# Eight-bank rotation for the forward transform of x1, and a new split of the second layernorm's tile normalisation between the scalar and vector engines

A Trainium2 kernel in raw Bass, reviewed for correctness before it was run.

## The reference

~~~python
import numpy as np
import jax
import jax.numpy as jnp
def _softmax(x, axis=-1):
    return jax.nn.softmax(x, axis=axis)
def _gelu(x):
    return jax.nn.gelu(x, approximate=True)
def _silu(x):
    return jax.nn.silu(x)
def _sigmoid(x):
    return jax.nn.sigmoid(x)
def _layernorm(x, axis=-1, eps=1e-05):
    m = jnp.mean(x, axis=axis, keepdims=True)
    v = jnp.var(x, axis=axis, keepdims=True)
    return (x - m) / jnp.sqrt(v + eps)
def _scatter_add(tgt, idx, src, axis=0):
    return tgt.at[idx].add(src)
def _segment_sum(src, seg, n):
    return jax.ops.segment_sum(src, seg, n)
kernel_name = 'mk_decoder_postln_d1_seqx_r4_4f0264'
def setup_inputs(seed: int=0):
    np.random.seed(seed)
    _w = jnp.asarray
    def _rec_inputs():
        import jax
        import jax.numpy as jnp
        _rk = jax.random.key(seed)
        x = 7.22e-05 + 1 * jax.random.normal(jax.random.fold_in(_rk, 1), (1, 2048, 256), jnp.float32)
        _lenS = 2048 - jax.random.randint(jax.random.fold_in(_rk, 7), (1,), 0, max(1, 2048 // 4) + 1, jnp.int32)
        _lenS2 = 1601 - jax.random.randint(jax.random.fold_in(_rk, 8), (1,), 0, max(1, 1601 // 4) + 1, jnp.int32)
        _ctx_1024P = jax.random.normal(jax.random.fold_in(_rk, 11), (1, 16, 256), jnp.float32)
        _ctx_1024c = jax.random.dirichlet(jax.random.fold_in(_rk, 511), 0.3 * jnp.ones((16,), jnp.float32), (1, 1601))
        _ctx_1024t = jnp.einsum('bsk,bkd->bsd', _ctx_1024c, _ctx_1024P)
        _ctx_1024t = _ctx_1024t * jax.lax.rsqrt(jnp.mean(jnp.square(_ctx_1024t)) + 1e-12) * 0.953939
        ctx_1024 = 4.13588e-05 + 0.999923 * (_ctx_1024t + 0.3 * jax.random.normal(jax.random.fold_in(_rk, 611), (1, 1601, 256), jnp.float32))
        return (x, ctx_1024)
    x, ctx_1024 = _rec_inputs()
    def _L0_attn_setup():
        import jax, jax.numpy as jnp
        import numpy as np
        EMBED_DIM = 256
        NUM_HEADS = 16
        HEAD_DIM = EMBED_DIM // NUM_HEADS
        key = jax.random.key(seed)
        k1, k2, k3 = jax.random.split(key, 3)
        inputs = jax.random.normal(k1, (4, 512, EMBED_DIM), dtype=jnp.float32)
        rotation_params = jax.random.normal(k2, (NUM_HEADS, HEAD_DIM), dtype=jnp.float32)
        entangle_params = jax.random.normal(k3, (NUM_HEADS, HEAD_DIM), dtype=jnp.float32)
        return {'inputs': inputs, 'rotation_params': rotation_params, 'entangle_params': entangle_params}
    _L0_attn_all = _L0_attn_setup()
    _L0_attn_in = {k: v for k, v in _L0_attn_all.items() if k in ('rotation_params', 'entangle_params')}
    del _L0_attn_all
    def _L0_xattn_setup():
        import math
        import jax, jax.numpy as jnp
        import numpy as np
        H = 16
        D_MODEL = 256
        DK = D_MODEL // H
        K_FACTOR = 2
        def _time_delay_agg_inference(v, corr):
            B, _, _, L = v.shape
            top_k = min(int(K_FACTOR * math.log(L)), L)
            mean_value = jnp.mean(corr, axis=(1, 2))
            weights, delay = jax.lax.top_k(mean_value, top_k)
            tmp_corr = jax.nn.softmax(weights, axis=-1)
            idx = (delay[:, :, None] + jnp.arange(L)) % L
            gathered = jnp.take_along_axis(v[:, None], idx[:, :, None, None, :], axis=-1)
            return jnp.einsum('bk,bkhdl->bhdl', tmp_corr, gathered)
        key = jax.random.key(seed)
        ks = jax.random.split(key, 11)
        B, L, D = (4, 512, D_MODEL)
        s = 1.0 / math.sqrt(D)
        return {'queries': jax.random.normal(ks[0], (B, L, D), jnp.float32), 'keys': jax.random.normal(ks[1], (B, L, D), jnp.float32), 'values': jax.random.normal(ks[2], (B, L, D), jnp.float32), 'Wq': jax.random.normal(ks[3], (D, H * DK), jnp.float32) * s, 'bq': jnp.zeros((H * DK,), jnp.float32), 'Wk': jax.random.normal(ks[4], (D, H * DK), jnp.float32) * s, 'bk': jnp.zeros((H * DK,), jnp.float32), 'Wv': jax.random.normal(ks[5], (D, H * DK), jnp.float32) * s, 'bv': jnp.zeros((H * DK,), jnp.float32), 'Wo': jax.random.normal(ks[6], (H * DK, D), jnp.float32) * s, 'bo': jnp.zeros((D,), jnp.float32)}
    _L0_xattn_all = _L0_xattn_setup()
    _L0_xattn_in = {k: v for k, v in _L0_xattn_all.items() if k in ('Wq', 'bq', 'Wk', 'bk', 'Wv', 'bv', 'Wo', 'bo')}
    del _L0_xattn_all
    def _L0_ffn_setup():
        import jax, jax.numpy as jnp
        import numpy as np
        B, S, IN, OUT = (4, 2048, 256, 256)
        EPS = 1e-06
        def _xla_quantized_matmul(x2d, weight_q, weight_scale):
            amax = jnp.max(jnp.abs(x2d), axis=-1, keepdims=True)
            x_scale = jnp.maximum(amax, EPS) / 127.0
            x_q = jnp.clip(jnp.round(x2d / x_scale), -128, 127).astype(jnp.int8)
            acc = jax.lax.dot_general(x_q, weight_q, (((1,), (1,)), ((), ())), preferred_element_type=jnp.int32)
            return acc.astype(jnp.float32) * x_scale * weight_scale[None, :]
        key = jax.random.key(seed)
        k1, k2, k3, k4 = jax.random.split(key, 4)
        x = jax.random.normal(k1, (B, S, IN), dtype=jnp.float32)
        weight_q = jax.random.randint(k2, (OUT, IN), -128, 128, dtype=jnp.int32).astype(jnp.int8)
        weight_scale = jax.random.uniform(k3, (OUT,), dtype=jnp.float32, minval=0.001, maxval=0.01)
        bias = jax.random.normal(k4, (OUT,), dtype=jnp.float32) * 0.01
        return {'x': x, 'weight_q': weight_q, 'weight_scale': weight_scale, 'bias': bias}
    _L0_ffn_all = _L0_ffn_setup()
    _L0_ffn_in = {k: v for k, v in _L0_ffn_all.items() if k in ('weight_q', 'weight_scale', 'bias')}
    del _L0_ffn_all
    return {'x': x, 'ctx_1024': ctx_1024, 'L0_attn_rotation_params': _L0_attn_in['rotation_params'], 'L0_attn_entangle_params': _L0_attn_in['entangle_params'], 'L0_xattn_Wq': _L0_xattn_in['Wq'], 'L0_xattn_bq': _L0_xattn_in['bq'], 'L0_xattn_Wk': _L0_xattn_in['Wk'], 'L0_xattn_bk': _L0_xattn_in['bk'], 'L0_xattn_Wv': _L0_xattn_in['Wv'], 'L0_xattn_bv': _L0_xattn_in['bv'], 'L0_xattn_Wo': _L0_xattn_in['Wo'], 'L0_xattn_bo': _L0_xattn_in['bo'], 'L0_ffn_weight_q': _L0_ffn_in['weight_q'], 'L0_ffn_weight_scale': _L0_ffn_in['weight_scale'], 'L0_ffn_bias': _L0_ffn_in['bias']}
def reference(x, ctx_1024, L0_attn_rotation_params, L0_attn_entangle_params, L0_xattn_Wq, L0_xattn_bq, L0_xattn_Wk, L0_xattn_bk, L0_xattn_Wv, L0_xattn_bv, L0_xattn_Wo, L0_xattn_bo, L0_ffn_weight_q, L0_ffn_weight_scale, L0_ffn_bias):
    import jax
    import jax.numpy as jnp
    def _L0_attn_ref(inputs, rotation_params, entangle_params):
        import jax, jax.numpy as jnp
        import numpy as np
        EMBED_DIM = 256
        NUM_HEADS = 16
        HEAD_DIM = EMBED_DIM // NUM_HEADS
        B, T, _ = inputs.shape
        x = inputs.reshape(B, T, NUM_HEADS, HEAD_DIM).transpose(0, 2, 1, 3)
        q = x * rotation_params[None, :, None, :]
        k = x * entangle_params[None, :, None, :]
        v = x
        scale = 1.0 / np.sqrt(HEAD_DIM).astype(np.float32)
        attn_scores = jnp.einsum('bhid,bhjd->bhij', q, k) * scale
        attn_weights = jax.nn.softmax(attn_scores, axis=-1)
        out = jnp.einsum('bhij,bhjd->bhid', attn_weights, v)
        out = out.transpose(0, 2, 1, 3).reshape(B, T, EMBED_DIM)
        return out
    def _L0_xattn_ref(queries, keys, values, Wq, bq, Wk, bk, Wv, bv, Wo, bo):
        import math
        import jax, jax.numpy as jnp
        import numpy as np
        H = 16
        D_MODEL = 256
        DK = D_MODEL // H
        K_FACTOR = 2
        def _time_delay_agg_inference(v, corr):
            B, _, _, L = v.shape
            top_k = min(int(K_FACTOR * math.log(L)), L)
            mean_value = jnp.mean(corr, axis=(1, 2))
            weights, delay = jax.lax.top_k(mean_value, top_k)
            tmp_corr = jax.nn.softmax(weights, axis=-1)
            idx = (delay[:, :, None] + jnp.arange(L)) % L
            gathered = jnp.take_along_axis(v[:, None], idx[:, :, None, None, :], axis=-1)
            return jnp.einsum('bk,bkhdl->bhdl', tmp_corr, gathered)
        B, Lq, _ = queries.shape
        Lk = keys.shape[1]
        q = (queries @ Wq + bq).reshape(B, Lq, H, DK)
        k = (keys @ Wk + bk).reshape(B, Lk, H, DK)
        v = (values @ Wv + bv).reshape(B, Lk, H, DK)
        if Lq > Lk:
            pad = ((0, 0), (0, Lq - Lk), (0, 0), (0, 0))
            k = jnp.pad(k, pad)
            v = jnp.pad(v, pad)
        else:
            k = k[:, :Lq]
            v = v[:, :Lq]
        qt = jnp.transpose(q, (0, 2, 3, 1))
        kt = jnp.transpose(k, (0, 2, 3, 1))
        vt = jnp.transpose(v, (0, 2, 3, 1))
        qf = jnp.fft.rfft(qt)
        kf = jnp.fft.rfft(kt)
        c = qf.real * kf.real + 1j * -(qf.imag * kf.imag)
        corr = jnp.fft.irfft(c, n=Lq).astype(qt.dtype)
        agg = _time_delay_agg_inference(vt, corr)
        out = jnp.transpose(agg, (0, 3, 1, 2)).reshape(B, Lq, H * DK)
        return out @ Wo + bo
    def _L0_ffn_ref(x, weight_q, weight_scale, bias):
        import jax, jax.numpy as jnp
        import numpy as np
        B, S, IN, OUT = (4, 2048, 256, 256)
        EPS = 1e-06
        def _xla_quantized_matmul(x2d, weight_q, weight_scale):
            amax = jnp.max(jnp.abs(x2d), axis=-1, keepdims=True)
            x_scale = jnp.maximum(amax, EPS) / 127.0
            x_q = jnp.clip(jnp.round(x2d / x_scale), -128, 127).astype(jnp.int8)
            acc = jax.lax.dot_general(x_q, weight_q, (((1,), (1,)), ((), ())), preferred_element_type=jnp.int32)
            return acc.astype(jnp.float32) * x_scale * weight_scale[None, :]
        orig_shape = x.shape
        x2d = x.reshape(-1, orig_shape[-1])
        out = _xla_quantized_matmul(x2d, weight_q, weight_scale)
        out = out.reshape(*orig_shape[:-1], out.shape[-1])
        out = out + bias
        return out
    x = _layernorm(x + _L0_attn_ref(x, L0_attn_rotation_params, L0_attn_entangle_params), axis=-1)
    x = _layernorm(x + _L0_xattn_ref(x, ctx_1024, ctx_1024, L0_xattn_Wq, L0_xattn_bq, L0_xattn_Wk, L0_xattn_bk, L0_xattn_Wv, L0_xattn_bv, L0_xattn_Wo, L0_xattn_bo), axis=-1)
    x = _layernorm(x + _L0_ffn_ref(x, L0_ffn_weight_q, L0_ffn_weight_scale, L0_ffn_bias), axis=-1)
    return x
_drawn_inputs = setup_inputs
def setup_inputs(seed=0):
    import zlib
    import numpy as np
    out = dict(_drawn_inputs(seed))
    spreads = {'L0_xattn_bq': (0.0, 2.0),
     'L0_xattn_bk': (0.0, 0.1),
     'L0_xattn_bv': (0.0, 0.1),
     'L0_xattn_bo': (0.0, 0.1)}
    factors = {'L0_ffn_bias': 44.124}
    for name, (base, spread) in spreads.items():
        noise = np.random.default_rng([zlib.crc32(name.encode()), seed]).standard_normal(out[name].shape)
        drawn = base * np.exp(spread * noise) if base else spread * noise
        out[name] = jnp.asarray(drawn.astype(out[name].dtype))
    for name, factor in factors.items():
        out[name] = (out[name] * factor).astype(out[name].dtype)
    return out
~~~

## The kernel before

This version passed the check below.

Parts that the change does not touch are left out, as marked.

~~~python
from contextlib import ExitStack
import math
import numpy as np
import concourse.bass as bass
from concourse import mybir
P = 128
F32 = mybir.dt.float32
BF16 = mybir.dt.bfloat16
I32 = mybir.dt.int32
ALU = mybir.AluOpType
ACT = mybir.ActivationFunctionType
AX = mybir.AxisListType
L, D, H, DH = 2048, 256, 16, 16
NT = L // P
LC = 1601
NCT = (LC + P - 1) // P
CT = D // P
ROWS = 6 * DH
KROWS = ROWS + 3
RING = 4
LOOPS = 3
UNITS = 16
AHEAD = 20
CHUNK = 512
NF = 9
EPS = 1e-5
TOPK = int(2 * math.log(L))
NEG = -3.0e38
ROUND = 1.5 * 2.0 ** 23
C1, S1, R2 = math.cos(math.pi / 8), math.sin(math.pi / 8), math.sqrt(0.5)
K_PARTS = [(0, 3, 0), (48, 2, 0), (80, 1, 0)]
Q_PARTS = [(0, 1, 0), (16, 1, 0), (32, 1, 0), (48, 1, 1), (64, 1, 1), (80, 1, 2)]
LOADS = len(K_PARTS) + len(Q_PARTS)
def tables():
    f1 = np.arange(NF)
    a, b = np.arange(P), np.arange(P)
    ang = 2 * np.pi * ((a[:, None, None] * (f1[None, :, None] + 16 * b[None, None, :])) % L) / L
# ... lines 38 to 56 left out
def decoder_layer(nc, A, out):
    ctx = ExitStack()
    base = (nc.sbuf_base + 31) // 32 * 32
    KB = 1024
# ... lines 61 to 64 left out
    O_X, O_Y, O_KV, O_KQ = 0, 16 * KB, 32 * KB, 64 * KB
    O_SP, O_P, O_OSB, O_V = 88 * KB, 120 * KB, 136 * KB, 140 * KB
# ... lines 67 to 85 left out
    ab = sb(O_OSB, [P, CT, 2 * D])
    x_sb = sb(O_X, [P, NT, D])
    y_sb = x_sb
    o_ring = [O_KQ, O_KQ + 8 * KB, O_KQ + 16 * KB, O_Y]
# ... lines 90 to 92 left out
    o_sb = [sb(O_OSB + 2 * KB * n, [P, CHUNK]) for n in range(2)]
    v_ring = [sb(O_Y + 8 * KB + 2 * KB * b, [P, NT, 32]) for b in range(RING)]
    kv = sb(O_KV, [P, NT, 2 * D])
    kvy = sb(O_SP, [P, 16, 2 * D])
    tab_fwd = sb(O_T1, [P, NF, 3, P])
    tab_inv = sb(O_T2, [P, NF, 2, P])
    mid = Region(O_FR, O_FR + 16 * KB)
    attn = [sb(O_V + KB * b, [P, NT, DH]) for b in range(RING)]
    bo_b, ws_b, fb_b = mid([P, D]), mid([P, D]), mid([P, D])
    wffn_words, wffn = mid([P, CT, 2 * D], I32), mid([P, CT, D], BF16)
    w16, e16 = mid([18, 16]), mid([16, 18])
    c_tiles, w_tiles = mid([16, P]), mid([16, P])
    sign, rj, ri, hh, hf = mid([P, 2]), mid([P, NF, 4]), mid([P, NF, 2]), mid([P, NF, 4]), mid([P, NF, 3])
    u_sb, uT, by_cos, by_sin = mid([P, 18]), mid([18, P]), mid([P, NF, 2]), mid([P, NF, 2])
    nbias = mid([P, NT])
    mv, rstd, expo = mid([P, NT, 2]), mid([P, NT]), mid([P, NT])
    stats = mid([P, NT, 2, 6])
    amax, xscale, xinv = mid([P, NT]), mid([P, NT]), mid([P, NT])
    top, wsum, wrec, nmax = mid([1, 16]), mid([1, 1]), mid([1, 1]), mid([1, 1])
    wrec_b = mid([P, 1])
# ... lines 113 to 117 left out
    ones_row = small([1, P])
    mx, negm, mrest = small([P, 2, NT, 2]), small([P, NT]), small([P, NT])
    msplit, mT, recip = small([P, 8, NT], BF16), small([3 * NT, P], BF16), small([P, 2, 4, 4])
    csum, gvec, bb, extra = small([P, CT]), small([P, CT]), small([1, 1]), small([1, 1])
    assert base + O_S + 5 * KB + 700 <= 212863
    x1 = sb(O_X, [P, NT, D])
    spec = sb(O_KV, [P, NF, 5, D])
    gtab = sb(O_KV + 46 * KB, [P, NF, 2, P])
    y1 = sb(O_P, [P, 16, D])
    scr1 = sb(O_Y, [P, 16, D])
# ... lines 128 to 131 left out
    c_big = sb(O_OSB, [P, 8, D])
    z = sb(O_SP, [P, NF, 2, D])
    zs_a, zs_b = sb(O_SP + 18 * KB, [P, 14, D]), sb(O_X, [P, 16, D])
    x2 = sb(O_Y, [P, NT, D])
    x2b = sb(O_KV, [P, NT, D])
    TILE_OF = [0, 8] + [t for n in range(1, 8) for t in (n, 16 - n)]
    GROUPS = 4
    xq = sb(O_KV + 16 * KB, [P, 4, D])
    xqc = sb(O_KV + 20 * KB, [P, 4, D])
    xqb = sb(O_KV + 24 * KB, [P, NT, D], BF16)
    xqT = sb(O_KV + 32 * KB, [P, NT, D], BF16)
    y3 = sb(O_SP, [P, NT, D])
    x3 = sb(O_X, [P, NT, D])
    ps = ctx.enter_context(nc.psum_tensor("ps", [P, 8, CHUNK], F32))
    mx_ps = [ps[:, 0:2, :], ps[:, 2:4, :]]
    def ex_bank(c, wide):
        return ps[:, c - 2 if wide and c >= 2 else 4 + c % 2, :]
    o_ps = [ps[:, 6 + n, :] for n in range(2)]
    out_t = [ps[:, 6 + n, 0:NT * 17].rearrange("p (s c d) -> p s c d", s=4, d=17) for n in range(2)]
    mt_ps = [ps[:, 6 + n, 384:448].bitcast(BF16) for n in range(2)]
    ks = nc.dram_tensor("k_parts", [3, D, L], BF16, kind="Internal").ap()
    qs = nc.dram_tensor("q_parts", [3, D, L], BF16, kind="Internal").ap()
    sems = {}
    def S(name):
        if name not in sems:
            sems[name] = ctx.enter_context(nc.semaphore(name))
        return sems[name]
    HALF = L // 2
    PIECES = [(0, 0, slice(0, HALF)), (1, 0, slice(0, HALF)), (0, 0, slice(HALF, L)), (1, 0, slice(HALF, L)),
              (0, 1, slice(0, L)), (1, 1, slice(0, L))]
    CTX_BANKS = (4, 5, 7)
# ... lines 163 to 165 left out
    SLOT_R = {0: 0, 8: 1, 4: 2, 2: 4, 6: 5, 1: 8, 7: 9, 3: 10, 5: 11}
    SLOT_I = {4: 3, 2: 6, 6: 7, 1: 12, 7: 13, 3: 14, 5: 15}
    X_ORDER = [0, 8, 4, 1, 7, 3, 5, 2, 6]
    F_ORDER = [0, 8, 4, 2, 6, 1, 7, 3, 5]
    slot = [zs_a[:, n, :] for n in range(14)] + [zs_b[:, n, :] for n in range(16)]
    F1, F2, G1, G3, SA1, SA2, SB1, SB2 = slot[22:30]
    O = {4: c_big[:, 4, :], 1: y1[:, 4, :], 2: y1[:, 5, :], 3: y1[:, 6, :], 5: y1[:, 7, :], 6: y1[:, 8, :], 7: y1[:, 9, :]}
    SD = c_big[:, 5, :]
# ... lines 174 to 183 left out
    def _(sp):
# ... lines 185 to 248 left out
        stores = 0
        for k in range(GROUPS):
            sp.wait_ge(S("x3_ready"), min(4 * k + 4, NT - 2))
            if k == GROUPS - 1:
                sp.wait_ge(S("x3_last"), 2)
            tiles = sorted(TILE_OF[4 * k:4 * k + 4])
# ... lines 255 to 261 left out
    def _(pe):
# ... lines 263 to 307 left out
        def exponents(b, c, j, e, wide):
            if not wide or (j == 0 and c < 2):
                pe.wait_ge(S("probs_ready"), e + 1)
            elif j == 0:
                pe.wait_ge(S("mx_free"), 2 * H * UNITS + 2)
            else:
# ... lines 314 to 368 left out
                    scores(it, n + 1, 2)
                    scores(it, n + 1, 3)
                if j == 13 and (not last or hb + 1 < count):
                    pe.wait_ge(S("attn_ready"), h)
                    turn_maxima(h + 1, (hb + 1) % 2)
                if not last or g < count * UNITS:
                    mb, tile, use = g // UNITS % RING, g % UNITS, (it * (RING * UNITS) + g) * 2
                    if tile == 0:
                        nth = it + g // UNITS // RING + (1 if mb else 0)
                        pe.wait_ge(kq_loaded[mb], nth * (16 * LOADS))
                    maxima(mb, 0, tile, use)
                    maxima(mb, 1, tile, use + 1)
                if j == UNITS - 1:
                    turn_out(h, hb % 2)
        for c in range(4):
            scores(0, 0, c)
        with pe.Fori(0, LOOPS) as it:
            heads(it, RING, False)
        heads(LOOPS, H - LOOPS * RING, True)
        def forward(src, cols, f, re, im):
            yr = src[:, SLOT_R[f], cols]
            odd = f not in (0, 8)
            pe.matmul(re, tab_fwd[:, f, 0, :], yr, start=True, stop=not odd)
            if odd:
                pe.matmul(re, tab_fwd[:, f, 2, :], src[:, SLOT_I[f], cols], start=False, stop=True)
            last = pe.matmul(im, tab_fwd[:, f, 1, :], yr, start=True, stop=not odd)
            if odd:
                last = pe.matmul(im, tab_fwd[:, f, 0, :], src[:, SLOT_I[f], cols], start=False, stop=True)
            return last
        pe.wait_ge(S("tabs_in"), 32)
        pe.wait_ge(S("kvy_ready"), 1)
        pe.wait_ge(S("mx_free"), 2 * H * UNITS + 2)
        pe.wait_ge(S("csum_ready"), CT)
        for c in range(CT):
            last = pe.matmul(ps[0:1, 3, 0:1], csum[:, c:c + 1], gvec[:, c:c + 1], start=(c == 0), stop=(c == CT - 1))
        last.then_inc(S("fold_ps"), 1)
        for n, f in enumerate(X_ORDER):
            if n == 3:
                pe.wait_ge(S("fold_sb"), 7)
            if n >= 4:
                pe.wait_ge(S("kf_sb"), n - 3)
            forward(kvy, slice(0, D), f, ps[:, n % 4, 0:D], ps[:, n % 4, D:2 * D]).then_inc(S("kf_ps"), 1)
        pe.wait_ge(S("probs_ready"), H * 64 + 2)
        pe.wait_ge(S("attn_ready"), H)
        for n, f in enumerate(X_ORDER):
            if f == 0:
                pe.wait_ge(S("y1_first"), 1)
            elif f == 4:
                pe.wait_ge(S("y1_four"), 1)
            elif f == 1:
                pe.wait_ge(S("y1_odd"), 1)
            elif f == 2:
                pe.wait_ge(S("y1_two"), 1)
            if n >= 4:
                pe.wait_ge(S("prod_done"), 2 * (n - 3))
            b = 4 + n % 4
            forward(y1, slice(0, D), f, ps[:, b, 0:D], ps[:, b, D:2 * D]).then_inc(S("x1f_ps"), 1)
        pe.wait_ge(S("rj_ready"), 4)
        o = ps[:, 0, 0:18].rearrange("p (f m) -> p f m", m=2)
        pe.matmul(o, tab_inv[:, 0, 0, :], rj[:, :, 0:2], start=True, stop=False)
        pe.matmul(o, tab_inv[:, 0, 1, :], rj[:, :, 2:4], start=False, stop=True).then_inc(S("u_ps"), 1)
        pe.wait_ge(S("u_sb"), 1)
        pe.transpose(ps[0:18, 1, 0:P], u_sb[:, :], ident[:, :]).then_inc(S("u_ps"), 1)
        pe.wait_ge(S("u_sb"), 2)
        pe.matmul(ps[0:16, 2, 0:P], w16[:, :], uT[:, :], start=True, stop=True).then_inc(S("corr_ps"), 1)
        for n, f in enumerate(F_ORDER):
            b = 3 + n % 4
            if n >= 4:
                pe.wait_ge(S("vf_sb"), 2 * (n - 3))
            forward(kvy, slice(D, 2 * D), f, ps[:, b, 0:D], ps[:, b, D:2 * D]).then_inc(S("vf_ps"), 1)
        pe.wait_ge(S("wrec_ready"), 1)
        pe.matmul(ps[:, 7, 0:1], ones_row[0:1, :], wrec[0:1, :], start=True, stop=True).then_inc(S("wrec_ps"), 1)
        pe.wait_ge(S("w_turned"), 16)
        pe.matmul(ps[:, 0, 0:18], w_tiles[:, :], e16[:, :], start=True, stop=True).then_inc(S("h_ps"), 1)
        pe.wait_ge(S("h_sb"), 4)
        o = ps[:, 1, 0:18].rearrange("p (f m) -> p f m", m=2)
        pe.matmul(o, tab_fwd[:, 0, 0, :], hh[:, :, 0:2], start=True, stop=False)
        pe.matmul(o, tab_fwd[:, 0, 1, :], hh[:, :, 2:4], start=False, stop=True).then_inc(S("h_ps"), 1)
        pe.wait_ge(S("vf_sb"), 2 * NF)
        for n, f in enumerate(F_ORDER):
            pe.wait_ge(S("g_ready"), 2 * (n + 1))
            if n >= 6:
                pe.wait_ge(S("z_sb"), n - 5)
            w = D if f in (0, 8) else 2 * D
            o = ps[:, 2 + n % 6, 0:w]
            if f in (0, 8):
                pe.matmul(o, gtab[:, f, 0, :], spec[:, f, 2, :], start=True, stop=False)
                last = pe.matmul(o, gtab[:, f, 1, :], spec[:, f, 3, :], start=False, stop=True)
            else:
                pe.matmul(o, gtab[:, f, 0, :], spec[:, f, 2:4, :].rearrange("p a c -> p (a c)"), start=True, stop=False)
                last = pe.matmul(o, gtab[:, f, 1, :], spec[:, f, 3:5, :].rearrange("p a c -> p (a c)"),
                                 start=False, stop=True)
            last.then_inc(S("z_ps"), 1)
        pe.wait_ge(S("wffn_ready"), 1)
        pe.wait_ge(S("z_sb"), NF)
        for k in range(GROUPS):
            pe.wait_ge(S("xqb_ready"), k + 1)
            for n in range(4):
                for c in range(CT):
                    o = 128 * n + 64 * c
                    last = pe.transpose(ps[:, k % 2, o:o + 64].bitcast(BF16), xqb[:, 4 * k + n, c * P:(c + 1) * P],
                                        identb[:, :])
            last.then_inc(S("xqT_ps"), 1)
            pe.wait_ge(S("xqT_sb"), k + 1)
            if k >= 2:
                pe.wait_ge(S("y3_made"), 4 * (k - 1))
            for n in range(4):
                for c in range(CT):
                    last = pe.matmul(ps[:, 4 + 2 * (k % 2) + n // 2, n % 2 * D:(n % 2 + 1) * D],
# ... lines 478 to 481 left out
    def _(act):
# ... lines 483 to 485 left out
        def part(m, n):
            kq, c, r = PIECES[n]
            if m == 0:
                act.wait_ge(S("full_ready"), n + 1)
            elif n < 4:
                act.wait_ge(S("rest_ready"), n + 1)
            else:
# ... lines 493 to 507 left out
        def copy_turned(h, bank, sent):
            act.wait_ge(S("mT_ready"), h + 1)
            if sent:
                act.wait_ge(*sent)
            act.activation(mT[:, :], mt_ps[bank][0:3 * NT, :], ACT.Copy).then_inc(S("mT_copied"), 1)
        for t in range(NCT):
            if t in (3, 5):
# ... lines 515 to 557 left out
        for r in range(4):
            exps(0, 0, r)
        with act.Fori(0, LOOPS) as it:
            heads(it, RING, False)
        heads(LOOPS, H - LOOPS * RING, True)
        act.wait_ge(S("fold_ps"), 3)
        act.activation(extra[0:1, :], ps[0:1, 3, 0:1], ACT.Copy).then_inc(S("fold_sb"), 1)
        for n, f in enumerate(X_ORDER):
            act.wait_ge(S("kf_ps"), n + 1)
            act.activation(spec[:, f, 0:2, :], ps[:, n % 4, :].rearrange("p (a c) -> p a c", a=2), ACT.Copy)\
               .then_inc(S("kf_sb"), 1)
            if 1 <= n <= 4:
                g = n - 1
                act.wait_ge(S("nbias_ready"), g + 1)
                for t in (8 + 2 * g, 9 + 2 * g):
                    act.activation(x1[:, t, :], y_sb[:, t, :], ACT.Identity, bias=nbias[:, t:t + 1],
                                   scale=rstd[:, t:t + 1]).then_inc(S("x1_act"), 1)
        act.wait_ge(S("u_ps"), 2)
        act.activation(uT[:, :], ps[0:18, 1, 0:P], ACT.Copy).then_inc(S("u_sb"), 1)
        act.wait_ge(S("corr_ps"), 1)
        act.activation(c_tiles[:, :], ps[0:16, 2, 0:P], ACT.Copy).then_inc(S("corr_tiles"), 1)
        for n, f in enumerate(F_ORDER):
            act.wait_ge(S("vf_ps"), n + 1)
            b = 3 + n % 4
            act.activation(spec[:, f, 2:4, :], ps[:, b, :].rearrange("p (a c) -> p a c", a=2), ACT.Copy)\
               .then_inc(S("vf_sb"), 1)
            act.activation(spec[:, f, 4, :], ps[:, b, 0:D], ACT.Copy, scale=-1.0).then_inc(S("vf_sb"), 1)
            if n == 3:
                act.wait_ge(S("nmax_ready"), 1)
                act.wait_ge(S("corr_sb"), 16)
                act.activation(e_row[0:1, :], c_row[0:1, :], ACT.Exp, bias=nmax[0:1, :]).then_inc(S("e_ready"), 1)
        act.wait_ge(S("hf_sb"), 2)
        for n, f in enumerate(F_ORDER):
            if n >= 2:
                act.wait_ge(S("g_ready"), 2 * (n - 1))
            act.activation(gtmp[:, n % 2, :, :], tab_inv[:, f, :, :], ACT.Copy, scale=hf[:, f, 0:1])\
               .then_inc(S("g_tmp"), 1)
        def norm2(k, first, last):
            act.wait_ge(S("nbias2_ready"), k + 1)
            for n in range(4 * k + first, 4 * k + last):
                act.activation(x2[:, n, :], x2[:, n, :], ACT.Identity, bias=nbias[:, n:n + 1],
                               scale=rstd[:, n:n + 1]).then_inc(S("x2_ready"), 1)
        norm2(0, 0, 4)
        for k in range(GROUPS):
            g = slice(4 * k, 4 * k + 4)
            act.wait_ge(S("xinv_ready"), k + 1)
            for n in range(4 * k, 4 * k + 4):
                act.activation(xq[:, n % 4, :], x2[:, n, :], ACT.Copy, bias=ROUND, scale=xinv[:, n:n + 1])\
                   .then_inc(S("xq_ready"), 1)
            if k + 1 < GROUPS:
                norm2(k + 1, 0, 2)
            act.wait_ge(S("xqc_ready"), k + 1)
            act.activation(xqb[:, g, :], xqc[:, :, :], ACT.Copy, bias=-ROUND).then_inc(S("xqb_ready"), 1)
            if k + 1 < GROUPS:
                norm2(k + 1, 2, 4)
            act.wait_ge(S("xqT_ps"), k + 1)
            act.activation(xqT[:, g, :], ps[:, k % 2, :].bitcast(BF16).rearrange("p (n c) -> p n c", n=4),
                           ACT.Copy).then_inc(S("xqT_sb"), 1)
        for n in range(NT - 2):
            if n % 4 == 0:
                act.wait_ge(S("nbias3_ready"), n // 4 + 1)
            act.activation(x3[:, TILE_OF[n], :], y3[:, n, :], ACT.Identity, bias=nbias[:, n:n + 1],
                           scale=rstd[:, n:n + 1]).then_inc(S("x3_ready"), 1)
    @block.gpsimd
    def _(pool):
        chain = [0]
        def link(ins):
            chain[0] += 1
            ins.then_inc(S("pool_chain"), 1)
            pool.wait_ge(S("pool_chain"), chain[0])
        def tt(o, a, b, op):
            return pool.tensor_tensor(o, a, b, op)
        def scaled(o, a, by):
            return pool.tensor_scalar(o, a, by, None, ALU.mult)
        pool.memset(ones_row[:, :], 1.0).then_inc(S("ones_set"), 1)
        pool.memset(kv[:, NCT - 1:NT, :], 0.0).then_inc(S("kv_zero"), 1)
        for n in (0, 2):
            r = PIECES[n][2]
            pool.wait_ge(S("part2_ready"), n + 1)
            tt(parts[2][:, 0, r], full[0][:, r], parts[1][:, 0, r], ALU.subtract).then_inc(S("part3_q"), 1)
        pool.wait_ge(S("part3_q"), 2)
        link(pool.memset(k_ring[2][ROWS:KROWS, :], 1.0))
        pool.sem_inc(S("k_ones"), 1)
        pool.wait_ge(S("full_ready"), 6)
        for b in range(RING):
            pool.memset(v_ring[b][:, :, 16:17], 1.0)
            pool.memset(v_ring[b][:, :, 17:32], 0.0).then_inc(S("v_set"), 1)
        for n in (4, 5):
            kq, c, r = PIECES[n]
            pool.wait_ge(S("part1_ready"), n + 1)
            tt(full[kq][:, r], full[kq][:, r], parts[3 * kq][:, c, r], ALU.subtract).then_inc(S("rest_late"), 1)
        for n in (4, 5):
            kq, c, r = PIECES[n]
            pool.wait_ge(S("rest_late"), n - 3)
            pool.wait_ge(S("part2_ready"), n + 1)
            tt(parts[3 * kq + 2][:, c, r], full[kq][:, r], parts[3 * kq + 1][:, c, r], ALU.subtract)\
                .then_inc(S("part3_late"), 1)
        pool.wait_ge(S("x_in"), 64)
        def take_values(h):
            if h >= RING:
                pool.wait_ge(S("quads_done"), (h - RING + 1) * UNITS + 2)
            pool.tensor_copy(v_ring[h % RING][:, :, 0:DH], x_sb[:, :, h * DH:(h + 1) * DH]).then_inc(S("v_ready"), 1)
        def residual(h):
            pool.wait_ge(S("attn_ready"), h + 1)
            tt(y_sb[:, :, h * DH:(h + 1) * DH], attn[h % RING][:, :, :], x_sb[:, :, h * DH:(h + 1) * DH], ALU.add)\
                .then_inc(S("attn_used"), 1)
        def even_side(x, y, s):
# ... lines 665 to 767 left out
        Z = lambda f: z[:, f, 1, :]
# ... lines 769 to 790 left out
        def with_bias(k):
            g = slice(4 * k, 4 * k + 4)
            pool.wait_ge(S("x2_ready"), 4 * k + 4)
            tt(x2b[:, g, :], x2[:, g, :], fb_b[:, :].unsqueeze(1).broadcast_to([P, 4, D]), ALU.add)\
                .then_inc(S("x2b_ready"), 1)
        def add_x2(k):
# ... lines 797 to 799 left out
            tt(y3[:, g, :], y3[:, g, :], x2b[:, g, :], ALU.add).then_inc(S("y3_ready"), 1)
        for k in range(GROUPS):
            with_bias(k)
            if k >= 2:
                add_x2(k - 2)
            if k + 2 < GROUPS:
                inverse_roots(k + 2, "var2")
        inverse_roots(0, "var3")
        add_x2(2)
        for k in range(1, GROUPS):
            inverse_roots(k, "var3")
    @block.vector
    def _(dve):
# ... lines 813 to 882 left out
        def heads(it, count, last):
            for n in range(count * UNITS):
# ... lines 885 to 893 left out
                if last and n == (count - 1) * UNITS + 4:
                    dve.wait_ge(S("attn_used"), H - 1 + RING)
                    for t in range(NT):
                        ins = dve.bn_stats(stats[:, t, 0, :], y_sb[:, t, 0:D - DH])
                    link(ins)
# ... lines 899 to 904 left out
        def moments(src, tiles, name):
# ... lines 906 to 910 left out
            last.then_inc(S(name), 1)
        def norm(dst, src, t):
            return dve.tensor_scalar(dst[:, t, :], src[:, t, :], mv[:, t, 0:1], rstd[:, t:t + 1],
                                     ALU.subtract, ALU.mult)
# ... lines 915 to 924 left out
        def ln1_norm(g):
# ... lines 926 to 928 left out
            dve.scalar_tensor_tensor(nbias[:, r], mv[:, r, 0], -1.0, rstd[:, r], ALU.mult, ALU.mult)\
               .then_inc(S("nbias_ready"), 1)
            norm(x1, y_sb, 2 * g)
            norm(x1, y_sb, 2 * g + 1).then_inc(S("x1_dve"), 1)
        def ln1_sums(g):
            dve.wait_ge(S("x1_dve"), g + 1)
# ... lines 935 to 949 left out
        ln1_norm(2)
        ln1_sums(1)
        ln1_norm(3)
        ln1_sums(2)
        second_stage(0)
        ln1_sums(3)
        second_stage(1)
        dve.wait_ge(S("y1_diff"), 4)
        for t in range(3):
            dve.tensor_tensor(s[:, 10 + t, :], y[:, 9 + t, :], y[:, 15 - t, :], ALU.subtract)
            last = dve.tensor_tensor(s[:, 13 + t, :], y[:, 9 + t, :], y[:, 15 - t, :], ALU.add)
        link(last)
        def stt(o, a, by, b, op):
            return dve.scalar_tensor_tensor(o, a, by, b, ALU.mult, op)
        g0 = junk[:, 0, :]
        g1 = junk[:, 1, :]
        v0, v1, v2, v3 = (c_big[:, n, :] for n in range(4))
        for side in range(2):
            b0, p = y[:, 8 + 4 * side, :], 10 + 3 * side
            ca, cb = (C1, S1) if side == 0 else (S1, C1)
            stt(v0, s[:, p + 1, :], R2, b0, ALU.add)
            if side == 0:
                stt(v1, s[:, p + 1, :], -R2, b0, ALU.add)
            else:
                stt(v1, s[:, p + 1, :], R2, b0, ALU.subtract)
            dve.tensor_scalar(g0, s[:, p + 2, :], cb, None, ALU.mult)
            link(dve.tensor_scalar(g1, s[:, p + 2, :], ca, None, ALU.mult))
            stt(v2, s[:, p, :], ca, g0, ALU.add)
            link(stt(v3, s[:, p, :], cb, g1, ALU.subtract))
            if side == 0:
                b4 = y[:, 12, :]
            o = 8 + 4 * side
            dve.tensor_tensor(y[:, o, :], v0, v2, ALU.add)
            dve.tensor_tensor(y[:, o + 2, :], v1, v3, ALU.add)
            if side == 0:
                dve.tensor_tensor(y[:, o + 1, :], v0, v2, ALU.subtract)
                last = dve.tensor_tensor(y[:, o + 3, :], v1, v3, ALU.subtract)
            else:
                dve.tensor_tensor(y[:, o + 1, :], v2, v0, ALU.subtract)
                last = dve.tensor_tensor(y[:, o + 3, :], v3, v1, ALU.subtract)
            link(last)
        dve.sem_inc(S("y1_odd"), 1)
        dve.wait_ge(S("cd_ready"), 2)
        d_sub, d_add = c_big[:, 4, :], c_big[:, 5, :]
        dve.tensor_tensor(d_sub, s[:, 5, :], s[:, 7, :], ALU.subtract)
        link(dve.tensor_tensor(d_add, s[:, 5, :], s[:, 7, :], ALU.add))
        stt(y[:, 4, :], d_sub, R2, s[:, 4, :], ALU.add)
        stt(y[:, 5, :], d_sub, -R2, s[:, 4, :], ALU.add)
        stt(y[:, 6, :], d_add, R2, s[:, 6, :], ALU.add)
        stt(y[:, 7, :], d_add, R2, s[:, 6, :], ALU.subtract).then_inc(S("y1_two"), 1)
        for n, f in enumerate(X_ORDER):
            dve.wait_ge(S("kf_sb"), n + 1)
            dve.wait_ge(S("x1f_ps"), n + 1)
            b = 4 + n % 4
            for m in range(2):
                if n:
                    dve.wait_ge(S("prod_done"), 2 * n - 1 + m)
                dve.tensor_tensor_reduce(out=junk[:, m, :], in0=ps[:, b, m * D:(m + 1) * D], in1=spec[:, f, m, :],
                                         scale=1.0, scalar=0.0, op0=ALU.mult, op1=ALU.add,
                                         accum_out=ri[:, f, m:m + 1]).then_inc(S("prod_done"), 1)
        dve.wait_ge(S("prod_done"), 2 * NF)
        dve.wait_ge(S("fold_sb"), 7)
        link(dve.scalar_tensor_tensor(extra[:, :], bb[:, :], float(LC), extra[:, :], ALU.mult, ALU.add))
        link(dve.scalar_tensor_tensor(ri[0:1, 0, 0:1], extra[:, :], float(L), ri[0:1, 0, 0:1], ALU.mult, ALU.add))
        dve.wait_ge(S("late_in"), 16 * 7)
        dve.tensor_copy(rj[:, :, 0], ri[:, :, 0]).then_inc(S("rj_ready"), 1)
        dve.tensor_scalar(rj[:, :, 1], ri[:, :, 1], sign[:, 1:2], None, ALU.mult).then_inc(S("rj_ready"), 1)
        dve.tensor_scalar(rj[:, :, 2], ri[:, :, 1], sign[:, 0:1], None, ALU.mult).then_inc(S("rj_ready"), 1)
        dve.tensor_copy(rj[:, :, 3], ri[:, :, 0]).then_inc(S("rj_ready"), 1)
        dve.tensor_copy(wffn[:, :, :], wffn_words[:, :, 0:2 * D:2]).then_inc(S("wffn_ready"), 1)
        cos_t, sin_t = (tab_fwd[:, :, m, 0:1].broadcast_to([P, NF, 2]) for m in range(2))
        dve.wait_ge(S("u_ps"), 1)
        up = ps[:, 0, 0:18].rearrange("p (f m) -> p f m", m=2)
        uv = u_sb[:, :].rearrange("p (f m) -> p f m", m=2)
        dve.tensor_tensor(by_cos[:, :, :], up, cos_t, ALU.mult)
        link(dve.tensor_tensor(by_sin[:, :, :], up, sin_t, ALU.mult))
        dve.tensor_tensor(uv[:, :, 0], by_cos[:, :, 0], by_sin[:, :, 1], ALU.subtract)
        dve.tensor_tensor(uv[:, :, 1], by_cos[:, :, 1], by_sin[:, :, 0], ALU.add).then_inc(S("u_sb"), 1)
        dve.wait_ge(S("corr_sb"), 16)
        link(dve.max(top[:, 0:8], c_row[:, :]))
        dve.tensor_scalar(nmax[:, :], top[:, 0:1], -1.0, None, ALU.mult).then_inc(S("nmax_ready"), 1)
        link(dve.match_replace(c2_row[:, :], top[:, 0:8], c_row[:, :], NEG))
        link(dve.max(top[:, 8:16], c2_row[:, :]))
        link(dve.memset(top[:, TOPK:16], NEG))
        link(dve.match_replace(w_row[:, :], top[:, 8:16], c2_row[:, :], NEG))
        dve.wait_ge(S("e_ready"), 1)
        dve.scalar_tensor_tensor(w_row[:, :], w_row[:, :], NEG, e_row[:, :], ALU.is_equal, ALU.mult,
                                 accum_out=wsum[:, :]).then_inc(S("w_ready"), 1)
        dve.wait_ge(S("w_ready"), 1)
        dve.reciprocal(wrec[:, :], wsum[:, :]).then_inc(S("wrec_ready"), 1)
        dve.wait_ge(S("wrec_ps"), 1)
        link(dve.tensor_copy(wrec_b[:, :], ps[:, 7, 0:1]))
        hp = ps[:, 0, 0:18].rearrange("p (f m) -> p f m", m=2)
        dve.wait_ge(S("h_ps"), 1)
        dve.scalar_tensor_tensor(by_cos[:, :, :], hp, wrec_b[:, 0:1], cos_t, ALU.mult, ALU.mult)
        link(dve.scalar_tensor_tensor(by_sin[:, :, :], hp, wrec_b[:, 0:1], sin_t, ALU.mult, ALU.mult))
        dve.tensor_tensor(hh[:, :, 0], by_cos[:, :, 0], by_sin[:, :, 1], ALU.subtract).then_inc(S("h_sb"), 1)
        dve.tensor_tensor(hh[:, :, 1], by_cos[:, :, 1], by_sin[:, :, 0], ALU.add).then_inc(S("h_sb"), 1)
        stt(hh[:, :, 2], by_sin[:, :, 0], -1.0, by_cos[:, :, 1], ALU.subtract).then_inc(S("h_sb"), 1)
        dve.tensor_tensor(hh[:, :, 3], by_cos[:, :, 0], by_sin[:, :, 1], ALU.subtract).then_inc(S("h_sb"), 1)
        hp2 = ps[:, 1, 0:18].rearrange("p (f m) -> p f m", m=2)
        dve.wait_ge(S("h_ps"), 2)
        dve.tensor_copy(hf[:, :, 0:2], hp2).then_inc(S("hf_sb"), 1)
        dve.tensor_scalar(hf[:, :, 2], hp2[:, :, 1], -1.0, None, ALU.mult).then_inc(S("hf_sb"), 1)
        dve.wait_ge(S("hf_sb"), 2)
        for n, f in enumerate(F_ORDER):
            dve.wait_ge(S("g_tmp"), n + 1)
# ... lines 1057 to 1068 left out
        C = lambda f: z[:, f, 0, :]
        tt = lambda o, a, b, op: dve.tensor_tensor(o, a, b, op)
        E = slot[0:9]
# ... lines 1072 to 1107 left out
        stt(E[6], V0, -R2, E[2], ALU.add)
        link(tt(E[8], E[0], V1, ALU.subtract))
        stt(E[2], V0, R2, E[2], ALU.add)
        tt(E[0], E[0], V1, ALU.add)
        tt(E[7], E[1], A1, ALU.subtract)
        link(tt(E[5], E[3], A2, ALU.subtract))
        tt(E[1], E[1], A1, ALU.add)
        tt(E[3], E[3], A2, ALU.add)
        dve.wait_ge(S("sines_ready"), 1)
        W1, W2, H1, H3 = (y1[:, n, :] for n in range(4))
        dve.tensor_scalar(W1, SB1, C1, None, ALU.mult)
        dve.tensor_scalar(W2, SB1, S1, None, ALU.mult)
        stt(O[2], SD, R2, F2, ALU.add)
        link(stt(O[6], SD, R2, F2, ALU.subtract))
        stt(H1, SA1, S1, W1, ALU.add)
        link(stt(H3, SA1, C1, W2, ALU.subtract))
        tt(O[1], H1, G1, ALU.add)
        tt(O[7], H1, G1, ALU.subtract)
        tt(O[3], H3, G3, ALU.add)
        link(tt(O[5], H3, G3, ALU.subtract))
        def group_out(k):
            for n in range(2 * k, 2 * k + 2):
                if n == 0:
                    dve.tensor_copy(x2[:, 0, :], E[0])
                    last = dve.tensor_copy(x2[:, 1, :], E[8])
                else:
                    tt(x2[:, 2 * n, :], E[n], O[n], ALU.add)
                    last = tt(x2[:, 2 * n + 1, :], E[n], O[n], ALU.subtract)
            link(last)
            moments(x2, range(4 * k, 4 * k + 4), "var2")
        def negated_mean(k, name, done):
            g = slice(4 * k, 4 * k + 4)
            dve.wait_ge(S(name), k + 1)
            dve.wait_ge(S(name + "_root"), k + 1)
            dve.scalar_tensor_tensor(nbias[:, g], mv[:, g, 0], -1.0, rstd[:, g], ALU.mult, ALU.mult)\
               .then_inc(S(done), 1)
        group_out(0)
        group_out(1)
        def scale_out(k):
            dve.wait_ge(S("ffn_ps"), k + 1)
            for n in range(4):
                t = 4 * k + n
                dve.scalar_tensor_tensor(y3[:, t, :], ps[:, 4 + 2 * (k % 2) + n // 2, n % 2 * D:(n % 2 + 1) * D],
                                         xscale[:, t:t + 1], ws_b[:, :], ALU.mult, ALU.mult)\
                   .then_inc(S("y3_made"), 1)
        def moments3(k):
            dve.wait_ge(S("y3_ready"), k + 1)
            moments(y3, range(4 * k, 4 * k + 4), "var3")
        negated_mean(0, "var2", "nbias2_ready")
        for k in range(GROUPS):
            g = slice(4 * k, 4 * k + 4)
            if k + 1 < GROUPS:
                negated_mean(k + 1, "var2", "nbias2_ready")
            dve.wait_ge(S("x2_ready"), 4 * k + 4)
            link(dve.tensor_reduce(amax[:, g], x2[:, g, :], AX.X, ALU.max, apply_absolute_value=True))
            link(dve.tensor_scalar(xscale[:, g], amax[:, g], 1e-6, 1.0 / 127.0, ALU.max, ALU.mult))
            dve.reciprocal(xinv[:, g], xscale[:, g]).then_inc(S("xinv_ready"), 1)
            if k >= 2:
                scale_out(k - 2)
            if k + 2 < GROUPS:
                group_out(k + 2)
            if k == 3:
                moments3(0)
            dve.wait_ge(S("xq_ready"), 4 * k + 4)
            if k:
                dve.wait_ge(S("xqb_ready"), k)
            dve.tensor_scalar(xqc[:, :, :], xq[:, :, :], ROUND - 128.0, ROUND + 127.0, ALU.max, ALU.min)\
               .then_inc(S("xqc_ready"), 1)
        scale_out(2)
        moments3(1)
        negated_mean(0, "var3", "nbias3_ready")
        moments3(2)
        negated_mean(1, "var3", "nbias3_ready")
        scale_out(3)
        dve.wait_ge(S("x2b_ready"), 4)
        dve.wait_ge(S("y3_made"), NT)
        dve.tensor_tensor(y3[:, 12:16, :], y3[:, 12:16, :], x2b[:, 12:16, :], ALU.add).then_inc(S("y3_ready"), 1)
        negated_mean(2, "var3", "nbias3_ready")
        moments3(3)
        negated_mean(3, "var3", "nbias3_ready")
        for n in (NT - 2, NT - 1):
            dve.tensor_scalar(x3[:, TILE_OF[n], :], y3[:, n, :], mv[:, n, 0:1], rstd[:, n:n + 1],
                              ALU.subtract, ALU.mult).then_inc(S("x3_last"), 1)
def kernel(**inputs):
    import concourse.bacc as bacc
    from concourse.bass_utils import run_bass_kernel_spmd
    a = {k: np.asarray(v) for k, v in inputs.items()}
    def cols(v):
        return np.ascontiguousarray(v.reshape(CT, P).T)
    def rows_of(v):
        return np.ascontiguousarray(np.broadcast_to(v[None, :], (P, v.shape[0])))
    arrays = {
        "x": a["x"][0], "xT": a["x"][0].T, "ctxT": a["ctx_1024"][0].T,
        "cols": np.concatenate([cols(a[n].reshape(-1)) for n in (
            "L0_attn_rotation_params", "L0_attn_entangle_params", "L0_xattn_bq", "L0_xattn_bk", "L0_xattn_bv")], 1),
        "weights": np.concatenate([a["L0_xattn_Wk"].T, a["L0_xattn_Wq"].T, a["L0_xattn_Wv"].T, a["L0_xattn_Wo"]], 0),
        "bo_b": rows_of(a["L0_xattn_bo"]), "ws_b": rows_of(a["L0_ffn_weight_scale"]), "fb_b": rows_of(a["L0_ffn_bias"]),
        "wffnT": a["L0_ffn_weight_q"].T.astype(np.int64),
        **tables(),
    }
    arrays = {k: np.ascontiguousarray(v) for k, v in arrays.items()}
    nc = bacc.Bacc("TRN2", target_bir_lowering=False, num_devices=1)
    handles = {k: nc.dram_tensor(k, v.shape, mybir.dt.from_np(v.dtype), kind="ExternalInput").ap()
               for k, v in arrays.items()}
    result = nc.dram_tensor("layer_out", [L, D], F32, kind="ExternalOutput").ap()
    decoder_layer(nc, handles, result)
    r = run_bass_kernel_spmd(nc, [arrays], core_ids=[0])
    return r.results[0]["layer_out"].reshape(1, L, D)
~~~

## The change

The forward transform of `y1` rotates over all eight PSUM banks instead of four, so TensorE can run ahead of VectorE's product reductions and waits only once for ScalarE to clear banks 0 to 3 and once for bank 4 to be consumed. In the second layernorm, the last two tiles (14 and 15) move from ScalarE to VectorE, which holds their mean and reciprocal root already. This shortens ScalarE's queue ahead of the last quantisation group. The arithmetic should stay the same.

~~~diff
--- before.py
+++ after.py
@@ -418,11 +418,13 @@
             elif f == 1:
                 pe.wait_ge(S("y1_odd"), 1)
             elif f == 2:
                 pe.wait_ge(S("y1_two"), 1)
-            if n >= 4:
-                pe.wait_ge(S("prod_done"), 2 * (n - 3))
-            b = 4 + n % 4
+            if n == 4:
+                pe.wait_ge(S("kf_sb"), NF)
+            elif n == 8:
+                pe.wait_ge(S("prod_done"), 2)
+            b = (4 + n) % 8
             forward(y1, slice(0, D), f, ps[:, b, 0:D], ps[:, b, D:2 * D]).then_inc(S("x1f_ps"), 1)
         pe.wait_ge(S("rj_ready"), 4)
         o = ps[:, 0, 0:18].rearrange("p (f m) -> p f m", m=2)
         pe.matmul(o, tab_inv[:, 0, 0, :], rj[:, :, 0:2], start=True, stop=False)
@@ -607,9 +609,9 @@
             if k + 1 < GROUPS:
                 norm2(k + 1, 0, 2)
             act.wait_ge(S("xqc_ready"), k + 1)
             act.activation(xqb[:, g, :], xqc[:, :, :], ACT.Copy, bias=-ROUND).then_inc(S("xqb_ready"), 1)
-            if k + 1 < GROUPS:
+            if k + 1 < GROUPS - 1:
                 norm2(k + 1, 2, 4)
             act.wait_ge(S("xqT_ps"), k + 1)
             act.activation(xqT[:, g, :], ps[:, k % 2, :].bitcast(BF16).rearrange("p (n c) -> p n c", n=4),
                            ACT.Copy).then_inc(S("xqT_sb"), 1)
@@ -999,9 +1001,9 @@
         stt(y[:, 7, :], d_add, R2, s[:, 6, :], ALU.subtract).then_inc(S("y1_two"), 1)
         for n, f in enumerate(X_ORDER):
             dve.wait_ge(S("kf_sb"), n + 1)
             dve.wait_ge(S("x1f_ps"), n + 1)
-            b = 4 + n % 4
+            b = (4 + n) % 8
             for m in range(2):
                 if n:
                     dve.wait_ge(S("prod_done"), 2 * n - 1 + m)
                 dve.tensor_tensor_reduce(out=junk[:, m, :], in0=ps[:, b, m * D:(m + 1) * D], in1=spec[:, f, m, :],
@@ -1157,8 +1159,11 @@
         for k in range(GROUPS):
             g = slice(4 * k, 4 * k + 4)
             if k + 1 < GROUPS:
                 negated_mean(k + 1, "var2", "nbias2_ready")
+            if k + 1 == GROUPS - 1:
+                for n in (NT - 2, NT - 1):
+                    norm(x2, x2, n).then_inc(S("x2_ready"), 1)
             dve.wait_ge(S("x2_ready"), 4 * k + 4)
             link(dve.tensor_reduce(amax[:, g], x2[:, g, :], AX.X, ALU.max, apply_absolute_value=True))
             link(dve.tensor_scalar(xscale[:, g], amax[:, g], 1e-6, 1.0 / 127.0, ALU.max, ALU.mult))
             dve.reciprocal(xinv[:, g], xscale[:, g]).then_inc(S("xinv_ready"), 1)
~~~

## The check

The check is the build for the chip, then a run in the instruction-level simulator with its race detector on. The run must end, and the outputs must be finite and agree with the reference within bounds. The ways it can end:

A. it passes
B. a data race: two accesses to the same memory (SBUF, PSUM or DRAM) that nothing orders, a PSUM bank conflict among them
C. a semaphore race: a wait that different increments can meet, or an increment or clear that is not ordered with a wait and can change what the wait sees
D. deadlock or hang: instructions wait on each other for ever, whether the build finds the cycle, the simulator stops, or the run times out
E. NaN or inf turns up in an output or on the way
F. wrong values: finite, but they differ from the reference by more than the check allows
G. a read of memory that was never written or still holds another tile's data, or an access out of bounds
H. the build refuses the kernel: no space, an operand or instruction that the hardware rules do not allow, or a check of the builder such as low-precision accumulation
I. the chip stops the program with an error

## The review, before the run

**Bank rotation, TensorE side.** `b = (4 + n) % 8` gives banks 4, 5, 6, 7, 0, 1, 2, 3, 4 for n = 0 to 8.
- Banks 4 to 7 keep their old guards, `probs_ready` and `attn_ready`.
- Banks 0 to 3 were last written by the `kvy` transforms and are read by ScalarE's `spec` copies. At n = 4 the wait is `kf_sb >= NF`, which is 9. ScalarE alone makes nine increments, so every copy has left those banks.
- The single fold result in bank 3 is covered by the earlier `fold_sb` wait.
- At n = 8 bank 4 is written again. `prod_done >= 2` means both products of n = 0 have finished, because VectorE alone increments `prod_done` and does so in order.

**Bank rotation, VectorE side.** The reader uses the same `(4 + n) % 8` and still waits for `x1f_ps >= n + 1` and `kf_sb >= n + 1`. TensorE then writes bank 0 for `u` only after `rj_ready >= 4`. VectorE signals that after `prod_done >= 2 * NF`, so banks 0 to 7 are all idle, including 3 to 6 for the `vf` transforms.

**Deadlock.** TensorE's `kf_sb` wait needs only earlier TensorE work and `nbias_ready`. No `y1_*` signal waits for anything in VectorE's product loop. No cycle appears.

**New VectorE normalisation, data.** With k = 2, `negated_mean(3, ...)` has waited for `var2` and `var2_root` to reach 4, so `mv` and `rstd` of tiles 14 and 15 are ready. `group_out(3)` ran on the same engine at k = 1. ScalarE now handles 12 and 13 through `norm2(3, 0, 2)` and skips 14 and 15, so each tile is normalised once. The in-place `tensor_scalar` uses identical input and output patterns. The formula (x − mean)·rstd equals ScalarE's scale-and-bias form up to rounding.

**`x2_ready` counts.** This is the place that deserves the least trust. ScalarE's running totals:
- 4 after `norm2(0, 0, 4)`
- 6 and 8 in its k = 0 trip
- 10 after `norm2(2, 0, 2)` in its k = 1 trip, and 12 after `norm2(2, 2, 4)`
- 14 after `norm2(3, 0, 2)` in its k = 2 trip

VectorE adds two, so the final total is 16 and the k = 3 waits are sound. The intermediate wait is not.

VectorE makes its two increments in trip k = 2, immediately before `dve.wait_ge(S("x2_ready"), 4 * k + 4)`, a wait for 12. That wait is meant to say tiles 8 to 11 are normalised. It can now be met by ten ScalarE increments plus VectorE's own two, while tiles 10 and 11 are unfinished.

Nothing else orders `norm2(2, 2, 4)` before that wait:
- ScalarE starts those two tiles after `xqc_ready >= 2` and after a four-tile `xqb` copy.
- VectorE sends that same `xqc_ready` at the end of its k = 1 trip and goes straight on to k = 2.
- `var2_root >= 4` comes from GpSimd after `with_bias(1)`, which needs only `x2_ready >= 8`.

Timing makes the early case likely. By the Trainium skill's "ScalarE: Activation LUTs" figures, the 1024-element `xqb` copy costs about 1 µs, and each normalisation with two pointer operands over 256 elements costs over 0.5 µs. VectorE has a tiny `nbias` operation and two 256-element operations, unless `var2_root` holds it back.

If the wait opens early, `tensor_reduce` reads `x2[:, 8:12, :]` while ScalarE is rewriting tiles 10 and 11 in place. GpSimd's `with_bias(2)` also waits for 12 and reads the same range. The damage would be a wrong `amax` and a wrong `x2b`. The unchanged code avoids this mixing for the third layernorm, where VectorE's two tiles use the separate `x3_last`.

The detector has two possible reports. One is the wait for 12 that different sets of increments can meet. The other is the unordered read and write of `x2` that follows. The wait executes before the read, so the semaphore report should come first.

**Closed.** Shapes, space and operand rules are unchanged in kind. There is no new uninitialised read and no new unordered PSUM sharing.

Chances: A 4%, B 22%, C 67%, D 2%, E 1%, F 2%, G 1%, H 1%, I 0%.

Forecast: C

## The result

The version failed with a semaphore race.

~~~text
SemaphoreRace: DVE (I-8750) waits for semaphore $192 x2_ready >= 12, which can be met by Activation (I-6687) (incremented it to 9), Activation (I-6688) (incremented it to 10), Activation (I-6692) (incremented it to 11), Activation (I-6693) (incremented it to 12) and also by Activation (I-6687) (incremented it to 9), Activation (I-6688) (incremented it to 10), DVE (I-8747) (incremented it to 13), DVE (I-8748) (incremented it to 14): on hardware the wait may pass after either.
~~~

## The repair

A later version passed the same check. Against the failing version:

~~~diff
--- before.py
+++ after.py
@@ -786,19 +786,21 @@
         def inverse_roots(k, name):
             g = slice(4 * k, 4 * k + 4)
             pool.wait_ge(S(name), k + 1)
             link(pool.tensor_scalar(rstd[:, g], mv[:, g, 1], EPS, None, ALU.add))
             tt(rstd[:, g], rstd[:, g], expo[:, g], ALU.pow).then_inc(S(name + "_root"), 1)
         inverse_roots(0, "var2")
         inverse_roots(1, "var2")
         def with_bias(k):
             g = slice(4 * k, 4 * k + 4)
-            pool.wait_ge(S("x2_ready"), 4 * k + 4)
+            pool.wait_ge(S("x2_ready"), min(4 * k + 4, NT - 2))
+            if k == GROUPS - 1:
+                pool.wait_ge(S("x2_last"), 2)
             tt(x2b[:, g, :], x2[:, g, :], fb_b[:, :].unsqueeze(1).broadcast_to([P, 4, D]), ALU.add)\
                 .then_inc(S("x2b_ready"), 1)
         def add_x2(k):
             g = slice(4 * k, 4 * k + 4)
             pool.wait_ge(S("x2b_ready"), k + 1)
             pool.wait_ge(S("y3_made"), 4 * k + 4)
             tt(y3[:, g, :], y3[:, g, :], x2b[:, g, :], ALU.add).then_inc(S("y3_ready"), 1)
         for k in range(GROUPS):
             with_bias(k)
@@ -1156,20 +1158,22 @@
             dve.wait_ge(S("y3_ready"), k + 1)
             moments(y3, range(4 * k, 4 * k + 4), "var3")
         negated_mean(0, "var2", "nbias2_ready")
         for k in range(GROUPS):
             g = slice(4 * k, 4 * k + 4)
             if k + 1 < GROUPS:
                 negated_mean(k + 1, "var2", "nbias2_ready")
             if k + 1 == GROUPS - 1:
                 for n in (NT - 2, NT - 1):
-                    norm(x2, x2, n).then_inc(S("x2_ready"), 1)
-            dve.wait_ge(S("x2_ready"), 4 * k + 4)
+                    norm(x2, x2, n).then_inc(S("x2_last"), 1)
+            dve.wait_ge(S("x2_ready"), min(4 * k + 4, NT - 2))
+            if k == GROUPS - 1:
+                dve.wait_ge(S("x2_last"), 2)
             link(dve.tensor_reduce(amax[:, g], x2[:, g, :], AX.X, ALU.max, apply_absolute_value=True))
             link(dve.tensor_scalar(xscale[:, g], amax[:, g], 1e-6, 1.0 / 127.0, ALU.max, ALU.mult))
             dve.reciprocal(xinv[:, g], xscale[:, g]).then_inc(S("xinv_ready"), 1)
             if k >= 2:
                 scale_out(k - 2)
             if k + 2 < GROUPS:
                 group_out(k + 2)
             if k == 3:
                 moments3(0)
~~~

## Which parts matter

Each of these was run through the same check:

- only the part of the repair at lines 795 to 795 (from `pool.wait_ge(S("x2_ready"), 4 * k + 4)`) of the failing version: failed with a semaphore race, as before
- only the part of the repair at lines 1165 to 1166 (from `norm(x2, x2, n).then_inc(S("x2_ready"), 1)`) of the failing version: deadlocked ("DeadlockException: Deadlock detected! / simulate(): machine quiescent with 25 timeline(s) still parked — deadlock: /   core 0 I-399: parked on SemWait { wait: SyncWait { sync_type: semaphore, id: 133, ant_name: Some("x3_ready"), wait_mode: sem_ge_imm, wait_value: Some(4), wait_reg: None }, receive_overhead_ns: 0 }")

## Why

**The fault.** One semaphore, `x2_ready`, counts normalised tiles for two engines, and nothing orders VectorE's two increments against ScalarE's ninth to twelfth. The change added `norm(x2, x2, n).then_inc(S("x2_ready"), 1)` on VectorE for tiles 14 and 15. It left the threshold waits `dve.wait_ge(S("x2_ready"), 4 * k + 4)` and `pool.wait_ge(S("x2_ready"), 4 * k + 4)` as they were. Those thresholds assume that tiles finish in the order 0 to 15, which held while ScalarE alone counted.

**The arithmetic.** ScalarE's increments run as follows:
- `norm2(0, 0, 4)` brings the count to 4.
- The two `norm2` calls of its trip k = 0 bring it to 8.
- In trip k = 1, `norm2(2, 0, 2)` gives 9 and 10 (tiles 8 and 9), and `norm2(2, 2, 4)` gives 11 and 12 (tiles 10 and 11).
- In trip k = 2, `norm2(3, 0, 2)` adds two more, 14 in all.

VectorE's two increments stand in its trip k = 2, since `k + 1 == GROUPS - 1`. They come directly before its wait for 4 * 2 + 4 = 12. That wait can be met by ScalarE's 9, 10, 11 and 12, or by 9 and 10 plus VectorE's own two. These are the two sets the message lists: I-6687, I-6688, I-6692, I-6693 against I-6687, I-6688, I-8747, I-8748.

**Nothing rules out the second set.** Before the two norms, VectorE waits for `var2` and `var2_root` to reach 4. GpSimd gives the fourth root after `with_bias(1)`, which needs `x2_ready` only at 8. ScalarE's `norm2(2, 2, 4)` follows `xqc_ready` at 2 and the `xqb` copy, and neither holds VectorE back before its wait for 12.

**In the simulated run the good order happened.** VectorE's increments are reported as 13 and 14, so ScalarE had already reached 12. The detector objected to the possible order.

**The repair.** The cure is the increment moved to `x2_last`. `x2_ready` then has one producer whose increments are in order, so 12 again means tiles 0 to 11. This restores the missing ordering and does not merely silence the check. It also mends GpSimd's wait for 12 in `with_bias(2)`, which had the same ambiguity although the tool named only VectorE's.

The other lines follow from the count. `x2_ready` now ends at 14, so the k = 3 waits become `min(4 * k + 4, NT - 2)` plus `x2_last` at 2. That pair stands for all 16 tiles.

**What the part runs show.**
- The GpSimd part alone left VectorE incrementing `x2_ready`, and the race stayed.
- The VectorE part alone brought no race report but deadlocked. GpSimd's `with_bias(3)` still waited for 16, and the code holds only 14 increments.
- In GpSimd's code `add_x2(1)` stands after `with_bias(3)`, so `y3_ready` stays at 1. VectorE's `moments3(1)` waits for 2, and `negated_mean(0, "var3", "nbias3_ready")` stands after it.
- ScalarE waits for that `nbias3_ready` before its first `x3` tile, so the sync engine's wait for `x3_ready` at 4 is never met. This is the parked wait in the message.

Both parts are therefore needed. Only the moved increment addresses the race.

**Lines left alone.** The bank rotation and ScalarE's `if k + 1 < GROUPS - 1:` stand unchanged in the version that passed.

**Not settled.** No run shows the wait opening early, or a data race report on `x2`.

## On a chip

It could do harm: if VectorE's two increments land before ScalarE finishes tiles 10 and 11, `tensor_reduce` and `with_bias(2)` may read those tiles un-normalised or half rewritten, giving a wrong `amax` and a wrong `x2b`. This rests on the code and on the tool's words "on hardware the wait may pass after either"; whether a chip's timing ever produces that order is not shown.

## The review in hindsight

The forecast was right. The deciding step was to total `x2_ready` per engine and per trip and then test the intermediate threshold: "It can now be met by ten ScalarE increments plus VectorE's own two". That is the second set in the tool's message. The review also checked that `var2_root >= 4` needs only `x2_ready >= 8`, found GpSimd's wait for 12, and pointed to `x3_last` as the pattern that avoids the mixing, which is the form the repair took.

One flaw: "Timing makes the early case likely". The message gives VectorE's increments as 13 and 14, so in the simulated run ScalarE reached 12 first. The estimate counted VectorE's own short operations and left the wait for GpSimd's root as an aside. That a race would be reported did not depend on it, since the detector needs only a possible order.

## What to carry to other kernels

When part of a counted job moves to a second engine, recheck every wait on its semaphore that lies below the final total: with two unordered producers a count below that total may no longer say which items are done. Give the second producer its own semaphore, in line with the Trainium skill's "DMA: Bandwidth & Descriptors", which asks for one semaphore per in-flight slot when completions can fill each other's counts. Then recount the old semaphore for every consumer, and add a wait on the new one wherever a consumer uses the moved items and no other wait already orders it after them. One wait left at the old total hangs the kernel, as the run of the VectorE part alone showed. A simulated run in the good order does not clear such a wait.
